# A change to a kernel

A Trainium2 kernel in raw Bass. Each change is traced through the code before it is run; then its result is given, and at the end why.

## The inputs

The reference program's inputs, by name, type and shape:

~~~text
x: float32 [4, 512, 512]
ctx_1024: float32 [4, 512, 256]
L0_xattn_in_proj_w: float32 [512, 256]
L0_xattn_conv_w: float32 [512, 1, 4]
L0_xattn_conv_b: float32 [512]
L0_xattn_x_proj_w: float32 [48, 512]
L0_xattn_dt_proj_w: float32 [512, 16]
L0_xattn_dt_proj_b: float32 [512]
L0_xattn_A_log: float32 [512, 16]
L0_xattn_D: float32 [512]
L0_ffn_gate_w: float32 [16, 512]
L0_ffn_sgate_w: float32 [1, 512]
L0_ffn_w13: float32 [16, 704, 512]
L0_ffn_w2: float32 [16, 512, 352]
L0_ffn_shared_gate_up_w: float32 [2816, 512]
L0_ffn_shared_down_w: float32 [512, 1408]
L1_xattn_in_proj_w: float32 [512, 256]
L1_xattn_conv_w: float32 [512, 4]
L1_xattn_conv_b: float32 [512]
L1_xattn_x_proj_w: float32 [48, 512]
L1_xattn_dt_proj_w: float32 [512, 16]
L1_xattn_dt_proj_b: float32 [512]
L1_xattn_A_log: float32 [512, 16]
L1_xattn_D: float32 [512]
L1_ffn_w_gate: float32 [2048, 512]
L1_ffn_w_up: float32 [2048, 512]
L1_ffn_w_down: float32 [512, 2048]
~~~

## The kernel

This version passes the check below. Parts that the changes do not touch are left out, as marked.

~~~python
import concourse.bass as bass
from concourse import mybir
from contextlib import ExitStack
F32 = mybir.dt.float32
F16 = mybir.dt.float16
BF16 = mybir.dt.bfloat16
I32 = mybir.dt.int32
U32 = mybir.dt.uint32
ALU = mybir.AluOpType
ACT = mybir.ActivationFunctionType
AX = mybir.AxisListType
ds = bass.ds
P = 128
B, L, H = 4, 512, 512
T = B * L
TT = T // P
DM = 256
DI, NS, DC, DR = 512, 16, 4, 16
KC = DI // P
HC = KC // 2
HK = H // P
E, TOPK, IE = 16, 4, 352
ISH = 1408
NSH = ISH // IE
CSH = ISH // P
TS = 256
NTS = T // TS
NU = NTS * CSH
# ... lines 29 to 32 left out
WE = 4 * 2 * IE + 3 * H
WC = HK * 2 * P + H
NEX = E + NSH
WS = 256.0
XS = 256.0
HS = 16.0
R = 4
WR = 3
IF = 2048
FC = IF // 512
FK = IF // P
STEPS = 2 * NS
EPS = 1e-5
ROUND = 12582912.0
ICH = [(0, 128), (128, 128), (256, 96)]
SHIFT = 2
# ... lines 49 to 51 left out
    first, end, out = (c - 2 * NSH) * P, IE - 2 * P, []
    at = first
# ... lines 54 to 60 left out
class Mem:
    def __init__(self, nc, ctx, tag):
        self.nc, self.ctx, self.tag, self.sems = nc, ctx, tag, []
    def sb(self, name, shape, dt=F32):
        return self.ctx.enter_context(self.nc.sbuf_tensor(f"{self.tag}_{name}", shape, dt))
    def ps(self, name, shape, dt=F32):
        return self.ctx.enter_context(self.nc.psum_tensor(f"{self.tag}_{name}", shape, dt))
    def sem(self, name):
        self.sems.append(self.ctx.enter_context(self.nc.semaphore(f"{self.tag}_{name}")))
        return self.sems[-1]
    def clear(self):
        with self.nc.Block() as block:
            @block.sync
            def _(sp):
                for s in self.sems:
                    sp.sem_clear(s)
class Ssm:
# ... lines 78 to 83 left out
        self.w_in = m.sb("w_in", [P, 2, DI])
        self.w_x = m.sb("w_x", [P, KC, 96 + DR])
        self.w_up = m.sb("w_up", [P, DI])
# ... lines 87 to 92 left out
        self.ident = m.sb("ident", [P, P])
# ... lines 94 to 100 left out
        self.hs = m.sb("hs", [P, R, HC, L])
# ... lines 102 to 115 left out
        self.loaded = m.sem("loaded")
# ... lines 117 to 131 left out
        self.q_rdy = m.sem("q_rdy")
        self.ln_rdy = m.sem("ln_rdy")
# ... lines 134 to 159 left out
        for dst, src in [(self.ident[:], d["ident"]), (self.sel[:], d["sel"][:, 0:NS if self.alone else 2 * NS, :]),
                         (self.w_in[:], d[f"w_in{l}"].rearrange("(k p) n -> p k n", p=P)),
                         (self.w_x[:], d[f"w_x{l}"].rearrange("(k p) n -> p k n", p=P)),
                         (self.w_up[96:96 + DR, :], d[f"w_up{l}"]),
                         (self.cw[:], d[f"cw{l}"].rearrange("(k p) n -> p k n", p=P)),
                         (self.cb[:], d[f"cb{l}"]), (self.db[:], d[f"db{l}"]), (self.Dv[:], d[f"D{l}"]),
# ... lines 166 to 231 left out
    def pe_sum(self, pe, s, j, last=False):
# ... lines 233 to 275 left out
        own = self.acc[:, h * HC:(h + 1) * HC, :]
        self.nc.scalar.activation(own, own, ACT.Exp, scale=-1.0).then_inc(self.e_rdy, 1)
    def act_ln(self, act, b, h):
        act.wait_ge(self.q_rdy, 2 * b + h + 1)
        own = self.tmp[:, h * HC:(h + 1) * HC, :]
        self.nc.scalar.activation(own, own, ACT.Ln, bias=1.0).then_inc(self.ln_rdy, 1)
# ... lines 282 to 299 left out
    def dve_start(self, dve):
        nc = self.nc
        dve.wait_ge(self.loaded, 160)
        for c in range(KC if self.alone else 0):
            nc.vector.tensor_scalar(self.diagD[:, c, :], self.ident[:], self.Dv[:, c:c + 1], None,
                                    ALU.mult).then_inc(self.diag_rdy, 1)
        nc.vector.memset(self.dA[:, :, :, 0:1], 0.0).then_inc(self.diag_rdy, 1)
        dve.sem_inc(self.bu_done, 1)
        dve.sem_inc(self.scan_done, self.ring)
# ... lines 309 to 318 left out
        V, q, part, rest, ps = self.nc.vector, 5 * b, self.bc3[:, b % self.dbl, :], self.low[64:96, :], self.bank_x()
# ... lines 320 to 329 left out
        V, e, t = self.nc.vector, self.acc[:, h * HC:(h + 1) * HC, :], self.tmp[:, h * HC:(h + 1) * HC, :]
# ... lines 331 to 335 left out
        V, own = self.nc.vector, slice(h * HC, (h + 1) * HC)
# ... lines 337 to 343 left out
        V, own = self.nc.vector, slice(h * HC, (h + 1) * HC)
# ... lines 345 to 368 left out
    def pool_y_init(self, pool, b):
        U = self.U[:, b % self.dbl, :, :]
# ... lines 371 to 375 left out
        Y = self.U[:, b % self.dbl, half * HC:(half + 1) * HC, :]
# ... lines 377 to 404 left out
        w_in = [m.sem(f"w_in{i}") for i in range(2)]
# ... lines 406 to 577 left out
            def _(pool):
                def low(j):
                    pool.wait_ge(ws_rdy, j + 1)
                    if j >= 2:
                        pool.wait_ge(w_out[j % 2], 32 * (j // 2))
                    nc.gpsimd.tensor_tensor(wlo[:, j % 2, :], wst[:, j % 2, :], whi[:, j % 2, :],
                                            ALU.subtract).then_inc(lo_rdy, 1)
                S.pool_start(pool)
                for at in EARLY:
                    low(chunk(-1, at))
                for s in range(NST):
                    b, _, _, at = place(s)
                    S.pool_step(pool, s, s % R)
                    if chunk(b, at) is not None:
                        low(chunk(b, at))
# ... lines 593 to 596 left out
        ident = m.sb("ident", [P, P])
        Y = m.sb("Y", [P, TT, L])
        xT = m.sb("xT", [P, 4, HK, P])
        st = m.sb("st", [P, 2, TT, 6])
        mv = m.sb("mv", [P, TT, 2])
        sd = m.sb("sd", [P, 2, TT])
        rstd = m.sb("rstd", [P, 2, TT])
        nmr = m.sb("nmr", [P, 2, TT])
        eps = m.sb("eps", [P, 1])
        G = m.sb("G", [P, TT, L])
        xn = m.sb("xn", [P, 4, H])
# ... lines 608 to 611 left out
        loaded = m.sem("loaded")
        y_in = [m.sem(f"y_in{i}") for i in range(B)]
        eps_rdy = m.sem("eps_rdy")
        st_rdy = m.sem("st_rdy")
        mv_rdy = m.sem("mv_rdy")
        sd_rdy = m.sem("sd_rdy")
        rs_rdy = m.sem("rs_rdy")
        ln_rdy = m.sem("ln_rdy")
        g_rdy = m.sem("g_rdy")
        yg_rdy = m.sem("yg_rdy")
        tr_rdy = m.sem("tr_rdy")
        x_rdy = m.sem("x_rdy")
        xn_rdy = m.sem("xn_rdy")
# ... lines 625 to 631 left out
            def _(sp):
                sp.dma_start(ident[:], d["ident"]).then_inc(loaded, 16)
                if l == 0:
                    sp.dma_start(wr[:], d["w_router"].rearrange("(k p) n -> p k n", p=P)).then_inc(loaded, 16)
                    for i in range(TT):
                        sp.wait_ge(xn_rdy, i + 1)
                        sp.dma_start(r["xn_d"][i * P:(i + 1) * P, :], xn[:, i % 4, :]).then_inc(xn_out[i % 4], 16)
                    for q in range(4):
                        sp.wait_ge(xn_out[q], 16 * TT // 4)
# ... lines 641 to 673 left out
                    nc.vector.scalar_tensor_tensor(out=nmr[:, 1, own], in0=r["mv"][:, own, 0], scalar=-1.0,
                                                   in1=rstd[:, 1, own], op0=ALU.mult, op1=ALU.mult).then_inc(ln_rdy, 1)
# ... lines 676 to 723 left out
            def _(pool):
                for i in range(TT):
                    pool.wait_ge(y_in[i // KC], 16)
                    pool.wait_ge(g_rdy, i + 1)
                    nc.gpsimd.tensor_tensor(Y[:, i, :], Y[:, i, :], G[:, i, :], ALU.mult).then_inc(yg_rdy, 1)
# ... lines 729 to 731 left out
                def y_transpose(b):
                    pe.wait_ge(yg_rdy, (b + 1) * KC)
                    for t in range(KC):
                        i = b * KC + t
                        if i >= 4:
                            pe.wait_ge(x_rdy, i - 3)
                        for c in range(KC):
                            tr = nc.tensor.transpose(pt[i % 4][:, c, :], Y[:, b * KC + c, t * P:(t + 1) * P], ident[:])
                        tr.then_inc(tr_rdy, 1)
# ... lines 741 to 764 left out
def routing(nc, d, r):
    with ExitStack() as ctx:
        m = Mem(nc, ctx, "rt")
        tri = m.sb("tri", [P, P])
        ones = m.sb("ones", [P, P])
# ... lines 770 to 789 left out
        pos = m.sb("pos", [P, TT, TOPK])
# ... lines 791 to 803 left out
        loaded = m.sem("loaded")
# ... lines 805 to 812 left out
        with nc.Block() as block:
# ... lines 814 to 830 left out
            def _(act):
                act.wait_ge(mx_rdy, 1)
                nc.scalar.activation(ex[:], ex[:], ACT.Exp).then_inc(e_rdy, 1)
                nc.scalar.activation(r["sig"][:], r["logit"][:, :, E], ACT.Sigmoid).then_inc(fin, 1)
            @block.vector
            def _(dve):
                n = [0]
                def own(ins):
                    ins.then_inc(step, 1)
                    n[0] += 1
                    dve.wait_ge(step, n[0])
# ... lines 842 to 885 left out
                V.tensor_copy(r["pos"][:], pos[:])
# ... lines 887 to 902 left out
                V.tensor_copy(r["first"][:], start[0:1, :])
# ... lines 904 to 906 left out
                dve.wait_ge(oh_used, TT * TOPK)
                own(V.tensor_copy(r["idx"][:], pi[:]))
            @block.tensor
            def _(pe):
                pe.wait_ge(loaded, 112)
                pe.wait_ge(m_rdy, 1)
                Mf = M[:].rearrange("p t e -> p (t e)")
                nc.tensor.matmul(pr_[:], tri[:], Mf, start=True, stop=True).then_inc(rk_rdy, 1)
                nc.tensor.matmul(pc[:], ones[:], Mf, start=True, stop=True).then_inc(rk_rdy, 1)
                G = TT * TOPK
                for g in range(G):
                    pe.wait_ge(oh_rdy, g + 1)
# ... lines 919 to 924 stand in the diff
        S = Ssm(nc, m, 1, d, dbl=1, ring=2, alone=False)
        ident = S.ident
        Wreg = r["Wreg"]
# ... lines 928 to 931 left out
        xtl = m.sb("xtl", [P, 2, HK, P], F16)
        hth = m.sb("hth", [P, 3, P], F16)
# ... lines 934 to 945 stand in the diff
        pg, pu, py = pgu[0][:, 0:IE], pgu[1][:, 0:IE], pys[0]
        ph = pys[1][:, 0:3 * P].rearrange("p (q n) -> p q n", q=3)
        w_in = m.sem("w_in")
# ... lines 949 to 959 left out
        s_dn = m.sem("s_dn")
        s_y = m.sem("s_y")
        xg_in = [m.sem(f"xg_in{i}") for i in range(2)]
        tx_rdy = m.sem("tx_rdy")
        xh_rdy = m.sem("xh_rdy")
        xl_rdy = m.sem("xl_rdy")
# ... lines 966 to 989 left out
        with nc.Block() as block:
# ... lines 991 to 1011 left out
            def _(pool):
                S.pool_start(pool)
                def fetch(g):
                    nc.gpsimd.indirect_dma_start(
                        out=xg[:, g % 2, :], out_offset=None, in_=r["xn_d"],
                        in_offset=bass.IndirectOffsetOnAxis(ap=r["idx"][:, g:g + 1], axis=0)).then_inc(xg_in[g % 2], 16)
                for slot in range(NU + NSTEP):
                    g = slot - NU
                    if g == -4:
                        pool.wait_ge(sx_tr, TT)
                        fetch(0)
                        fetch(1)
# ... lines 1024 to 1029 stand in the diff
                    s, half, n = step(b, at)
                    if at == PRO:
                        S.pool_y_init(pool, b)
                    else:
                        S.pool_add(pool, b, 1 - half, s - 1, (s - 1) % R)
                    S.pool_step(pool, s, s % R)
                    if at == PER - 1:
                        S.pool_add(pool, b, half, s, s % R)
            @block.tensor
            def _(pe):
# ... lines 1040 to 1094 left out
                def up(g, w, n, between):
                    pe.wait_ge(xl_rdy, g + 1)
                    pe.wait_ge(w_rdy, n)
                    for k in range(HK):
                        if k == 2:
                            between()
                        for xt, z in ((xth, 0), (xth, 1), (xtl, 0)):
                            for ps, o in ((pg, 0), (pu, IE)):
                                mm = nc.tensor.matmul(ps, xt[:, g % 2, k, :], w_of(w, z, P, k * 2 * IE + o, IE),
                                                      start=(k == 0 and z == 0 and xt is xth), stop=(k == HK - 1 and xt is xtl))
                    mm.then_inc(gu_rdy, 1)
# ... lines 1106 to 1109 left out
                for slot in range(NU + NSTEP):
# ... lines 1111 to 1124 left out
                    if g >= 0:
# ... lines 1126 to 1133 left out
                        if g >= 1:
# ... lines 1135 to 1140 stand in the diff
                        S.pe_in(pe, b, at)
# ... lines 1142 to 1161 left out
            def _(act):
# ... lines 1163 to 1200 left out
                for slot in range(NU + NSTEP):
# ... lines 1202 to 1242 left out
                        S.act_u(act, b)
# ... lines 1244 to 1249 stand in the diff
                    y_store(g)
                S.store_y(act, y_ssm, B - 1)
# ... lines 1252 to 1254 left out
            def _(dve):
                def sx_low(i):
# ... lines 1257 to 1259 left out
                    nc.vector.scalar_tensor_tensor(out=xsl[:, t % 2, :, own], in0=px[:], scalar=XS, in1=xsh[:, t % 2, :, own],
                                                   op0=ALU.mult, op1=ALU.subtract).then_inc(sx_lo, 1)
# ... lines 1262 to 1279 left out
                def x_lo(g):
                    dve.wait_ge(xh_rdy, g + 1)
                    nc.vector.scalar_tensor_tensor(out=xtl[:, g % 2, :, :], in0=px[:], scalar=XS, in1=xth[:, g % 2, :, :],
                                                   op0=ALU.mult, op1=ALU.subtract).then_inc(xl_rdy, 1)
# ... lines 1284 to 1288 left out
                def silu_up(g):
                    dve.wait_ge(sg_rdy, g + 1)
                    nc.vector.scalar_tensor_tensor(out=sg, in0=sg, scalar=1.0, in1=pg,
                                                   op0=ALU.add, op1=ALU.mult).then_inc(gt_rdy, 1)
                    dve.wait_ge(gt_rdy, g + 1)
                    nc.vector.scalar_tensor_tensor(out=hh, in0=pu, scalar=0.5 * HS / (XS * WS) ** 2, in1=sg,
# ... lines 1295 to 1300 stand in the diff
                for slot in range(NU + NSTEP):
                    g = slot - NU
# ... lines 1303 to 1319 left out
                    if g == 0:
# ... lines 1321 to 1330 stand in the diff
                        S.dve_split(dve, b)
                    if at in (7, 8):
                        S.dve_t(dve, b, at - 7)
                    if at in (8, 9):
                        S.dve_delta(dve, b, at - 8)
# ... lines 1336 to 1448 stand in the diff
        sx = m.sb("sx", [P, TT, 5])
        hm = m.sb("hm", [P, 2, FC])
        rnd = m.sb("rnd", [P, 1])
# ... lines 1452 to 1455 left out
        pg = [m.ps(f"pg{i}", [P, 512]) for i in range(2)]
# ... lines 1457 to 1466 stand in the diff
        xs_rdy = m.sem("xs_rdy")
        xr_rdy = m.sem("xr_rdy")
        xq_rdy = m.sem("xq_rdy")
        tx_rdy = m.sem("tx_rdy")
# ... lines 1471 to 1476 left out
        rnd_rdy = m.sem("rnd_rdy")
        hq_rdy = m.sem("hq_rdy")
        th_rdy = m.sem("th_rdy")
        hqT_rdy = m.sem("hqT_rdy")
# ... lines 1481 to 1494 stand in the diff
                n = [0]
                def own(ins):
# ... lines 1497 to 1508 stand in the diff
                    own(V.tensor_reduce(s[:, 0:1], xn[:, i % 2, :], AX.X, ALU.max, apply_absolute_value=True))
# ... lines 1510 to 1512 left out
                    V.reciprocal(s[:, 2:3], s[:, 1:2]).then_inc(xs_rdy, 1)
                def add(i):
# ... lines 1515 to 1523 stand in the diff
                        dve.wait_ge(sg_rdy, g + 1)
                        V.scalar_tensor_tensor(out=own_f, in0=pu[g % 2][:], scalar=sx[:, i, 4:5], in1=own_f,
                                               op0=ALU.mult, op1=ALU.mult).then_inc(gh_rdy, 1)
# ... lines 1527 to 1532 stand in the diff
                    own(V.tensor_scalar(s[:, 1:2], s[:, 0:1], 1.0 / 127.0, EPS, ALU.mult, ALU.add))
                    V.tensor_scalar(s[:, 3:4], s[:, 1:2], wsc[:, 2:3], None, ALU.mult)
                    V.reciprocal(s[:, 2:3], s[:, 1:2]).then_inc(s_rdy, 1)
# ... lines 1536 to 1539 left out
                    for a in range(2):
                        half = slice(a * IF // 2, (a + 1) * IF // 2)
                        dve.wait_ge(rnd_rdy, 2 * i + a + 1)
                        V.tensor_scalar(hq[:, i % 2, half], gg[:, i % 2, half], -ROUND, 127.0, ALU.add,
                                        ALU.min).then_inc(hq_rdy, 1)
                    if i:
                        add(i - 1)
# ... lines 1547 to 1560 stand in the diff
                    act.wait_ge(xs_rdy, i + 1)
                    nc.scalar.activation(xi, xi, ACT.Identity, bias=rnd[:], scale=sx[:, i, 2:3]).then_inc(xr_rdy, 1)
                def x_evac(i):
                    act.wait_ge(tx_rdy, i + 1)
                    nc.scalar.copy(xqT[:, i % 2, :, :], pt[0][:, 0:HK, :]).then_inc(xqT_rdy, 1)
                def h_evac(i, a):
# ... lines 1567 to 1579 stand in the diff
                        nc.scalar.activation(gg[:, i % 2, f * 512:(f + 1) * 512], pg[g % 2][:], ACT.Silu,
                                             scale=sx[:, i, 3:4]).then_inc(sg_rdy, 1)
                        if f == 0 and i + 1 < TT:
# ... lines 1583 to 1589 stand in the diff
                    act.wait_ge(s_rdy, i + 1)
                    for a in range(2):
                        half = gg[:, i % 2, a * IF // 2:(a + 1) * IF // 2]
# ... lines 1593 to 1609 stand in the diff
                        pe.wait_ge(hqT_rdy, 2 * (i - 2) + 1)
                    for k in range(HK):
                        tr = nc.tensor.transpose(pt[0][:, k, :], xq[:, i % 2, k * P:(k + 1) * P], ident[:])
                    tr.then_inc(tx_rdy, 1)
                def h_transpose(i, a):
# ... lines 1615 to 1619 left out
                    for k in range(8):
                        o = (8 * a + k) * P
                        tr = nc.tensor.transpose(pt[a][:, k, :], hq[:, i % 2, o:o + P], ident[:])
                    tr.then_inc(th_rdy, 1)
# ... lines 1624 to 1637 stand in the diff
                        if g >= 2:
                            pe.wait_ge(gh_rdy, g - 1)
                        for ps, w in ((pg, 0), (pu, 1)):
                            for k in range(HK):
                                mm = nc.tensor.matmul(ps[g % 2][:], xqT[:, i % 2, k, :], Wq[w][:, k, f * 512:(f + 1) * 512],
                                                      start=(k == 0), stop=(k == HK - 1))
# ... lines 1644 to 1649 stand in the diff
                        down(i - 1)
# ... lines 1651 to 1653 left out
def bass_program(nc, d, out):
# ... lines 1655 to 1658 left out
    y_ssm = nc.dram_tensor("y_ssm", (T, L), F32).ap()
    with ExitStack() as ctx:
        m = Mem(nc, ctx, "all")
        X = m.sb("X", [P, TT, H])
        ssm_first(nc, d, X, y_ssm)
# ... lines 1664 to 1669 stand in the diff
            "w8": m.sb("w8", [P, TT, 8]),
            "pos": m.sb("pos", [P, TT, TOPK], U32),
            "idx": m.sb("idx", [P, NSTEP], U32),
            "tab": m.sb("tab", [1, 2, NSTEP], I32),
            "first": m.sb("first", [1, E], I32),
# ... lines 1675 to 1677 left out
        with nc.sbuf_tensor("all_Wreg", [P, 2 * CSH * WC], F16) as Wreg:
# ... lines 1679 to 1689 stand in the diff
    c = np.ascontiguousarray
# ... lines 1691 to 1734 left out
        up = w13[e].reshape(2 * IE, HK, P).transpose(2, 1, 0)
# ... lines 1736 to 1752 left out
~~~

## The check

Each version is built for the chip and then run in the instruction-level simulator with its race detector on. The run must end, and the outputs must be finite and agree with the reference within bounds. A version can fail by a data race, a semaphore race, a deadlock, NaN or inf, wrong values, a read of memory that it has not written, or a refusal by the build. The simulator fills memory that was never written with NaN and refuses most reads of bytes that still belong to an earlier tile.

## Change 1, to the kernel above

~~~diff
--- before.py
+++ after.py
@@ -919,6 +919,96 @@
                     nc.tensor.matmul(pi[:], ohp[:, g % 4, :], ohs[:, g % 4, :], start=(g == 0),
                                      stop=(g == G - 1)).then_inc(oh_used, 1)
         m.clear()
+class Ternary:
+    N = 24
+    ABS, TOTAL, ROUNDS = 3, 36, 40
+    LEAD = 3
+    def __init__(self, nc, m, d, r, xs, rest, hs, px_of):
+        self.nc, self.r, self.px_of = nc, r, px_of
+        self.src = [d[n].rearrange("(k p) (h n) -> p k h n", p=P, h=2) for n in ("w_gate", "w_up")]
+        self.src.append(d["w_down"].rearrange("(g h k p) n -> p g h k n", h=2, k=2, p=P))
+        self.W = [xs[:, 0, :], xs[:, 1, :]] + [rest[:, i * IF:(i + 1) * IF].bitcast(F32) for i in range(2)]
+        flat = hs[:].rearrange("p a b c -> p (a b c)")
+        self.q = flat[:, 0:IF // 2].bitcast(BF16)
+        self.ones = m.sb("tones", [P, P])
+        self.sum = m.sb("tsum", [P, 3, 8])
+        self.tot = m.sb("ttot", [P, 3])
+        self.inv = m.sb("tinv", [P, 3])
+        self.rnd = m.sb("trnd", [P, 2])
+        self.w_in = [m.sem(f"tw_in{i}") for i in range(4)]
+        self.set_rdy = m.sem("tset_rdy")
+        self.abs_rdy = m.sem("tabs_rdy")
+        self.tot_rdy = m.sem("ttot_rdy")
+        self.all_rdy = m.sem("tall_rdy")
+        self.sc_rdy = m.sem("tsc_rdy")
+        self.up_rdy = m.sem("tup_rdy")
+        self.clip_rdy = m.sem("tclip_rdy")
+        self.q_rdy = m.sem("tq_rdy")
+        self.q_out = m.sem("tq_out")
+    def job(self, g):
+        for z, first, num, den in ((0, self.ABS, 3, 4), (1, self.ROUNDS, 2, 3)):
+            n = g - first
+            if n >= 0 and (n == 0 or n * num // den > (n - 1) * num // den) and n * num // den < self.N:
+                return z, n * num // den
+        return None
+    def act_load(self, act, j):
+        n, w = j % self.N, self.W[j % 4]
+        if j >= 4:
+            last = j - 4
+            if last < self.N:
+                act.wait_ge(self.abs_rdy, last + 1)
+            else:
+                act.wait_ge(self.q_rdy, last - self.N + 1)
+        z, k, h = n // 8, n % 8 // 2, n % 2
+        if z == 2:
+            w = w.rearrange("p (k n) -> p k n", k=2)
+        act.dma_start(w, self.src[z][:, k, h]).then_inc(self.w_in[j % 4], 16)
+    def act_abs(self, act, j):
+        act.wait_ge(self.w_in[j % 4], 16 * (j // 4 + 1))
+        if j:
+            act.wait_ge(self.abs_rdy, j)
+        self.nc.scalar.activation(self.q, self.W[j % 4], ACT.Abs,
+                                  accum_out=self.sum[:, j // 8, j % 8:j % 8 + 1]).then_inc(self.abs_rdy, 1)
+    def act_up(self, act, n):
+        j = self.N + n
+        act.wait_ge(self.w_in[j % 4], 16 * (j // 4 + 1))
+        if n == 0:
+            act.wait_ge(self.sc_rdy, 2)
+        w = self.W[j % 4]
+        self.nc.scalar.activation(w, w, ACT.Identity, bias=self.rnd[:, 0:1],
+                                  scale=self.inv[:, n // 8:n // 8 + 1]).then_inc(self.up_rdy, 1)
+    def pool_clip(self, pool, n):
+        w = self.W[(self.N + n) % 4]
+        pool.wait_ge(self.up_rdy, n + 1)
+        self.nc.gpsimd.tensor_scalar(w, w, ROUND + 1.0, ROUND - 1.0, ALU.min, ALU.max).then_inc(self.clip_rdy, 1)
+    def act_out(self, act, n):
+        act.wait_ge(self.clip_rdy, n + 1)
+        if n:
+            act.wait_ge(self.q_out, 16 * n)
+        self.nc.scalar.activation(self.q, self.W[(self.N + n) % 4], ACT.Identity,
+                                  bias=self.rnd[:, 1:2]).then_inc(self.q_rdy, 1)
+    def act_store(self, act, n):
+        z, k, h = n // 8, n % 8 // 2, n % 2
+        act.wait_ge(self.q_rdy, n + 1)
+        act.dma_start(self.r["wq_d"][z][:, k, h * IF // 2:(h + 1) * IF // 2], self.q).then_inc(self.q_out, 16)
+    def dve_start(self, dve):
+        self.nc.vector.memset(self.ones[:], 1.0).then_inc(self.set_rdy, 1)
+        self.nc.vector.memset(self.rnd[:, 0:1], ROUND).then_inc(self.set_rdy, 1)
+        self.nc.vector.memset(self.rnd[:, 1:2], -ROUND).then_inc(self.set_rdy, 1)
+    def dve_total(self, dve):
+        dve.wait_ge(self.abs_rdy, self.N)
+        self.nc.vector.reduce_sum(self.tot[:], self.sum[:], AX.X).then_inc(self.tot_rdy, 1)
+    def pe_total(self, pe):
+        pe.wait_ge(self.tot_rdy, 1)
+        pe.wait_ge(self.set_rdy, 3)
+        self.nc.tensor.matmul(self.px_of()[:, 0, 0:3], self.ones[:], self.tot[:], start=True, stop=True).then_inc(self.all_rdy, 1)
+        pe.wait_ge(self.sc_rdy, 1)
+    def dve_scale(self, dve):
+        V, wsc = self.nc.vector, self.r["wsc"]
+        dve.wait_ge(self.all_rdy, 1)
+        V.tensor_scalar(wsc[:], self.px_of()[:, 0, 0:3], 1.0 / (H * IF), EPS, ALU.mult, ALU.add).then_inc(self.sc_rdy, 1)
+        dve.wait_ge(self.sc_rdy, 1)
+        V.reciprocal(self.inv[:], wsc[:]).then_inc(self.sc_rdy, 1)
 def experts_and_ssm(nc, d, r, X, y_ssm):
     with ExitStack() as ctx:
         m = Mem(nc, ctx, "moe")
@@ -934,12 +1024,13 @@
         htl = m.sb("htl", [P, 3, P], F16)
         yo = m.sb("yo", [P, 2, H])
         sigs = m.sb("sigs", [P, TT])
-        xsh = m.sb("xsh", [P, 2, HK, TS], F16)
-        xsl = m.sb("xsl", [P, 2, HK, TS], F16)
+        xs_ = m.sb("xsp", [P, 2, 2 * HK * TS // 2])
+        xsh, xsl = [xs_[:, z, :].bitcast(F16).rearrange("p (t k n) -> p t k n", t=2, k=HK) for z in range(2)]
         sgs = m.sb("sgs", [P, 2, IE])
         sg, hh = sgs[:, 0, :], sgs[:, 1, :]
-        hsh = m.sb("hsh", [P, 3, TS], F16)
-        hsl = m.sb("hsl", [P, 3, TS], F16)
+        hs_ = m.sb("hsp", [P, 2, 3, TS], F16)
+        hsh, hsl = hs_[:, 0, :, :], hs_[:, 1, :, :]
+        Q = Ternary(nc, m, d, r, xs_, Wreg[:, WR * 2 * WE:], hs_, px_of=lambda: px)
         pgu = [m.ps(f"pgu{i}", [P, 512]) for i in range(2)]
         pys = [m.ps(f"pys{i}", [P, H]) for i in range(2)]
         px = m.ps("px", [P, HK, P])
@@ -1024,6 +1115,8 @@
                     if 0 <= g < NSTEP - 2:
                         pool.wait_ge(tx_rdy, g + 1)
                         fetch(g + 2)
+                    if g >= 0 and Q.job(g) and Q.job(g)[0] == 1:
+                        Q.pool_clip(pool, Q.job(g)[1])
                     b, at = entry(slot)
                     if at is None or at < PRO:
                         continue
@@ -1135,6 +1228,9 @@
                             h_transpose(g - 1)
                     else:
                         spread_b()
+                    if g == Q.TOTAL:
+                        pe.wait_ge(xl_rdy, g + 1)
+                        Q.pe_total(pe)
                     if -1 <= g < NSTEP - 1:
                         x_transpose(g + 1)
                     if at is not None and at < KC:
@@ -1244,6 +1340,24 @@
                     if at in (6, 7):
                         for c in range(2):
                             S.act_z(act, b, 2 * (at - 6) + c)
+                    if g == 1:
+                        act.wait_ge(s_dn, NU)
+                        for j in range(Q.LEAD):
+                            Q.act_load(act, j)
+                    job = Q.job(g) if g >= 0 else None
+                    if g >= 1 and Q.job(g - 1) and Q.job(g - 1)[0] == 1:
+                        Q.act_out(act, Q.job(g - 1)[1])
+                    if job:
+                        z, j = job
+                        if z == 0:
+                            Q.act_abs(act, j)
+                        else:
+                            Q.act_up(act, j)
+                    if g >= 2 and Q.job(g - 2) and Q.job(g - 2)[0] == 1:
+                        Q.act_store(act, Q.job(g - 2)[1])
+                    if job and z * Q.N + j + Q.LEAD < 2 * Q.N:
+                        Q.act_load(act, z * Q.N + j + Q.LEAD)
+                act.wait_ge(Q.q_out, 16 * Q.N)
                 h_hi(NSTEP - 1)
                 for g in range(NSTEP - 2, NSTEP):
                     y_evac(g)
@@ -1295,6 +1409,7 @@
                                                    op0=ALU.mult, op1=ALU.mult).then_inc(hh_rdy, 1)
                 nc.vector.tensor_scalar(sigs[:], r["sig"][:], 1.0 / (HS * WS), None, ALU.mult).then_inc(sg_scl, 1)
                 S.dve_start(dve)
+                Q.dve_start(dve)
                 dve.wait_ge(sg_scl, 1)
                 sx_low(0)
                 sx_low(1)
@@ -1321,10 +1436,14 @@
                         sh_y(NTS - 1)
                     if g >= 1:
                         h_lo(g - 1)
+                    if g == Q.TOTAL:
+                        Q.dve_scale(dve)
                     if -1 <= g < NSTEP - 1:
                         x_lo(g + 1)
                     if g >= 0:
                         silu_up(g)
+                    if g == Q.TOTAL - 1:
+                        Q.dve_total(dve)
                     if at is not None and at < KC:
                         S.dve_conv(dve, b, at)
                     if at == 6:
@@ -1336,113 +1455,24 @@
                         S.dve_du(dve, b, at - 8)
                 h_lo(NSTEP - 1)
         m.clear()
-def combine(nc, d, r, X, Wq, wsc):
-    with ExitStack() as ctx:
-        m = Mem(nc, ctx, "comb")
-        NR = 8
-        NP = 3 * 4
-        yr = m.sb("yr", [P, NR, H])
-        W = m.sb("W", [P, NP, IF])
-        ones = m.sb("ones", [P, P])
-        wsum = m.sb("wsum", [P, 3, 4])
-        wtot = m.sb("wtot", [P, 3])
-        inv = m.sb("inv", [P, 3])
-        rnd = m.sb("rnd", [P, 2])
-        pa = m.ps("pa", [P, 4])
-        got = [m.sem(f"got{i}") for i in range(NR)]
-        used = m.sem("used")
-        w_in = [m.sem(f"w_in{i}") for i in range(NP)]
-        ones_in = m.sem("ones_in")
-        abs_rdy = m.sem("abs_rdy")
-        tot_rdy = m.sem("tot_rdy")
-        all_rdy = m.sem("all_rdy")
-        sc_rdy = m.sem("sc_rdy")
-        rnd_rdy = m.sem("rnd_rdy")
-        up_rdy = m.sem("up_rdy")
-        clip_rdy = m.sem("clip_rdy")
-        wq_rdy = m.sem("wq_rdy")
-        src = [d[n].rearrange("(k p) n -> k p n", p=P)[k] for n in ("w_gate", "w_up") for k in range(4)]
-        src += [d["w_down"].rearrange("(g k p) n -> g p k n", k=4, p=P)[k] for k in range(4)]
-        with nc.Block() as block:
-            @block.sync
-            def _(sp):
-                sp.dma_start(ones[:], d["ones"]).then_inc(ones_in, 16)
-                for n in range(NP):
-                    dst = W[:, n, :] if n < 8 else W[:, n, :].rearrange("p (k n) -> p k n", k=4)
-                    sp.dma_start(dst, src[n]).then_inc(w_in[n], 16)
-            @block.gpsimd
-            def _(pool):
-                for g in range(TT * TOPK):
-                    i, k = g // TOPK, g % TOPK
-                    if g >= NR:
-                        pool.wait_ge(used, g - NR + 1)
-                    nc.gpsimd.indirect_dma_start(
-                        out=yr[:, g % NR, :], out_offset=None, in_=r["y_d"],
-                        in_offset=bass.IndirectOffsetOnAxis(ap=r["pos"][:, i, k:k + 1], axis=0)).then_inc(got[g % NR], 16)
-            @block.tensor
-            def _(pe):
-                pe.wait_ge(ones_in, 16)
-                pe.wait_ge(tot_rdy, 1)
-                nc.tensor.matmul(pa[:, 0:3], ones[:], wtot[:], start=True, stop=True).then_inc(all_rdy, 1)
-            @block.scalar
-            def _(act):
-                def up(n):
-                    nc.scalar.activation(W[:, n, :], W[:, n, :], ACT.Identity, bias=rnd[:, 0:1],
-                                         scale=inv[:, n // 4:n // 4 + 1]).then_inc(up_rdy, 1)
-                act.wait_ge(rnd_rdy, 2)
-                act.wait_ge(sc_rdy, 2)
-                up(0)
-                for n in range(NP):
-                    if n + 1 < NP:
-                        up(n + 1)
-                    act.wait_ge(clip_rdy, n + 1)
-                    nc.scalar.activation(Wq[n // 4][:, n % 4, :], W[:, n, :], ACT.Identity,
-                                         bias=rnd[:, 1:2]).then_inc(wq_rdy, 1)
-            @block.vector
-            def _(dve):
-                V = nc.vector
-                V.memset(rnd[:, 0:1], ROUND).then_inc(rnd_rdy, 1)
-                V.memset(rnd[:, 1:2], -ROUND).then_inc(rnd_rdy, 1)
-                def magnitude(n):
-                    dve.wait_ge(w_in[n], 16)
-                    V.tensor_reduce(wsum[:, n // 4, n % 4:n % 4 + 1], W[:, n, :], AX.X, ALU.add,
-                                    apply_absolute_value=True).then_inc(abs_rdy, 1)
-                def total():
-                    dve.wait_ge(abs_rdy, NP)
-                    V.reduce_sum(wtot[:], wsum[:], AX.X).then_inc(tot_rdy, 1)
-                def scales():
-                    dve.wait_ge(all_rdy, 1)
-                    V.tensor_scalar(wsc[:], pa[:, 0:3], 1.0 / (H * IF), EPS, ALU.mult, ALU.add).then_inc(sc_rdy, 1)
-                    dve.wait_ge(sc_rdy, 1)
-                    V.reciprocal(inv[:], wsc[:]).then_inc(sc_rdy, 1)
-                def clip(n):
-                    dve.wait_ge(up_rdy, n + 1)
-                    V.tensor_scalar(W[:, n, :], W[:, n, :], ROUND + 1.0, ROUND - 1.0, ALU.min, ALU.max).then_inc(clip_rdy, 1)
-                for g in range(TT * TOPK):
-                    i, k = g // TOPK, g % TOPK
-                    dve.wait_ge(got[g % NR], 16 * (g // NR + 1))
-                    if k:
-                        dve.wait_ge(used, g)
-                    V.scalar_tensor_tensor(out=X[:, i, :], in0=yr[:, g % NR, :], scalar=r["w8"][:, i, k:k + 1],
-                                           in1=X[:, i, :], op0=ALU.mult, op1=ALU.add).then_inc(used, 1)
-                    if 1 <= g <= NP:
-                        magnitude(g - 1)
-                    if g == NP:
-                        total()
-                    if g == NP + 2:
-                        scales()
-                    if NP + 4 <= g < 4 * NP + 4 and g % 3 == 1:
-                        clip((g - NP - 4) // 3)
-        m.clear()
-def quant_ffn(nc, d, r, X, Wq, wsc, out):
+def tail(nc, d, r, X, y_ssm, out):
     with ExitStack() as ctx:
         m = Mem(nc, ctx, "ffn")
+        NR = 16
+        Wq = [m.sb(f"Wq{i}", [P, 4, IF], BF16) for i in range(3)]
+        wsc = r["wsc"]
+        yr = m.sb("yr", [P, NR, H])
+        Y = m.sb("Y", [P, 2, KC, L])
+        G = m.sb("G", [P, 2, KC, L])
         ident = m.sb("ident", [P, P], BF16)
+        ident_f = m.sb("ident_f", [P, P])
         eps = m.sb("eps", [P, 1])
-        mv = r["mv"]
-        sd = m.sb("sd", [P, TT])
-        rstd = m.sb("rstd", [P, TT])
-        nmr = m.sb("nmr", [P, TT])
+        warm = m.sb("warm", [P, 1])
+        st = m.sb("st", [P, 2, TT, 6])
+        mv = m.sb("mv", [P, 2, TT, 2])
+        sd = m.sb("sd", [P, 2, TT])
+        rstd = m.sb("rstd", [P, 2, TT])
+        nmr = m.sb("nmr", [P, 2, TT])
         xn = m.sb("xn", [P, 2, H])
         xq = m.sb("xq", [P, 2, H], BF16)
         xqT = m.sb("xqT", [P, 2, HK, P], BF16)
@@ -1457,10 +1487,27 @@
         pu = [m.ps(f"pu{i}", [P, 512]) for i in range(2)]
         pt = [m.ps(f"pt{i}", [P, 8, P], BF16) for i in range(2)]
         pd = m.ps("pd", [P, H])
+        py = m.ps("py", [P, KC, P])
         loaded = m.sem("loaded")
+        w_in = [m.sem(f"w_in{i}") for i in range(3)]
+        y_in = [m.sem(f"y_in{i}") for i in range(B)]
+        got = [m.sem(f"got{i}") for i in range(NR)]
+        used = m.sem("used")
+        c_st = m.sem("c_st")
+        c_mv = m.sem("c_mv")
+        c_sd = m.sem("c_sd")
+        c_rs = m.sem("c_rs")
+        c_ln = m.sem("c_ln")
+        g_rdy = m.sem("g_rdy")
+        yg_rdy = m.sem("yg_rdy")
+        tr_rdy = m.sem("tr_rdy")
+        xa_rdy = m.sem("xa_rdy")
+        a_st = m.sem("a_st")
+        a_mv = m.sem("a_mv")
+        a_sd = m.sem("a_sd")
+        a_rs = m.sem("a_rs")
+        a_ln = m.sem("a_ln")
         eps_rdy = m.sem("eps_rdy")
-        sd_rdy = m.sem("sd_rdy")
-        ln_rdy = m.sem("ln_rdy")
         step = m.sem("step")
         xn_rdy = m.sem("xn_rdy")
         rnd_set = m.sem("rnd_set")
@@ -1481,14 +1528,81 @@
         dn_rdy = m.sem("dn_rdy")
         x_rdy = m.sem("x_rdy")
         o_out = m.sem("o_out")
+        COMBINED = {0: (5, 6, 7), 1: (8,), 2: (9,), 3: (10, 11), 4: (12,), 5: (13,), 6: (14,), 7: (15,)}
+        FETCHED = {0: (9,), 1: (10, 11), 2: (12,), 3: (13,), 4: (14,), 5: (15,)}
+        GATED = {(1, 2): 0, (1, 3): 1, (2, 0): 2, (2, 1): 3}
+        def gate_at(b, t, f):
+            first = (1, 0) if b == 0 else (0, 2)
+            if b + 1 < B and t == first[0] and 0 <= f - first[1] < 2:
+                return [(b + 1) * KC + 2 * (f - first[1]) + j for j in range(2)]
+            return []
+        def root_at(b, t, f):
+            return b + 1 < B and (t, f) == ((0, 3) if b == 0 else (0, 1))
+        ybank = [py] + [p[:].rearrange("p (k t) -> p k t", k=KC) for p in (pg[0], pg[1], pu[0])]
+        def y_bank(i):
+            return ybank[i] if i < KC else py
         with nc.Block() as block:
             @block.sync
             def _(sp):
+                def load_y(b):
+                    sp.dma_start(Y[:, b % 2, :, :], y_ssm[b * L:(b + 1) * L, :].rearrange("(k p) t -> p k t", p=P))\
+                      .then_inc(y_in[b], 16)
                 sp.dma_start(ident[:], d["ident_bf"]).then_inc(loaded, 16)
-                for i in range(TT):
+                sp.dma_start(ident_f[:], d["ident"]).then_inc(loaded, 16)
+                load_y(0)
+                sp.wait_ge(used, 2 * TOPK)
+                for z in range(2):
+                    sp.dma_start(Wq[z][:], r["wq_d"][z]).then_inc(w_in[z], 16)
+                load_y(1)
+                sp.dma_start(Wq[2][:], r["wq_d"][2]).then_inc(w_in[2], 16)
+                for b in range(2, B):
+                    sp.wait_ge(tr_rdy, KC * (b - 1))
+                    load_y(b)
+                    for i in range(KC * (b - 2), KC * (b - 1)):
+                        sp.wait_ge(x_rdy, i + 1)
+                        sp.dma_start(out[i * P:(i + 1) * P, :], X[:, i, :]).then_inc(o_out, 16)
+                for i in range(KC * (B - 2), TT):
                     sp.wait_ge(x_rdy, i + 1)
                     sp.dma_start(out[i * P:(i + 1) * P, :], X[:, i, :]).then_inc(o_out, 16)
                 sp.wait_ge(o_out, 16 * TT)
+            @block.gpsimd
+            def _(pool):
+                def fetch(i):
+                    for k in range(TOPK):
+                        g = i * TOPK + k
+                        if g >= NR:
+                            pool.wait_ge(used, g - NR + 1)
+                        nc.gpsimd.indirect_dma_start(
+                            out=yr[:, g % NR, :], out_offset=None, in_=r["y_d"],
+                            in_offset=bass.IndirectOffsetOnAxis(ap=r["pos"][:, i, k:k + 1], axis=0)).then_inc(got[g % NR], 16)
+                def y_gate(i):
+                    b, t = divmod(i, KC)
+                    if t == 0:
+                        pool.wait_ge(y_in[b], 16)
+                    pool.wait_ge(g_rdy, i + 1)
+                    y = Y[:, b % 2, t, :]
+                    nc.gpsimd.tensor_tensor(y, y, G[:, b % 2, t, :], ALU.mult).then_inc(yg_rdy, 1)
+                def x_clip(i):
+                    pool.wait_ge(xr_rdy, i + 1)
+                    if i >= 2:
+                        pool.wait_ge(tx_rdy, i - 1)
+                    nc.gpsimd.tensor_scalar(xq[:, i % 2, :], xn[:, i % 2, :], -ROUND, 127.0, ALU.add,
+                                            ALU.min).then_inc(xq_rdy, 1)
+                for i in range(KC + 1):
+                    fetch(i)
+                for i in range(KC):
+                    y_gate(i)
+                for i in range(KC + 1, 2 * KC + 1):
+                    fetch(i)
+                for i in range(TT):
+                    b, t = divmod(i, KC)
+                    if i + 1 < TT:
+                        x_clip(i + 1)
+                    for f in range(FC):
+                        for j in gate_at(b, t, f):
+                            y_gate(j)
+                    for j in FETCHED.get(i, ()):
+                        fetch(j)
             @block.vector
             def _(dve):
                 V = nc.vector
@@ -1497,12 +1611,36 @@
                     ins.then_inc(step, 1)
                     n[0] += 1
                     dve.wait_ge(step, n[0])
-                V.memset(rnd[:], ROUND).then_inc(rnd_set, 1)
-                V.memset(eps[:], EPS).then_inc(eps_rdy, 1)
-                dve.wait_ge(sd_rdy, 1)
-                own(V.reciprocal(rstd[:], sd[:]))
-                V.scalar_tensor_tensor(out=nmr[:], in0=mv[:, :, 0], scalar=-1.0, in1=rstd[:], op0=ALU.mult,
-                                       op1=ALU.mult).then_inc(ln_rdy, 1)
+                def weighted(i, k):
+                    g = i * TOPK + k
+                    dve.wait_ge(got[g % NR], 16 * (g // NR + 1))
+                    if k:
+                        dve.wait_ge(used, g)
+                    V.scalar_tensor_tensor(out=X[:, i, :], in0=yr[:, g % NR, :], scalar=r["w8"][:, i, k:k + 1],
+                                           in1=X[:, i, :], op0=ALU.mult, op1=ALU.add).then_inc(used, 1)
+                def combined(i):
+                    dve.wait_ge(used, (i + 1) * TOPK)
+                    V.bn_stats(st[:, 0, i, :], X[:, i, :]).then_inc(c_st, 1)
+                    dve.wait_ge(c_st, i + 1)
+                    V.bn_aggr(mv[:, 0, i, :], st[:, 0, i, :]).then_inc(c_mv, 1)
+                def combine(i):
+                    for k in range(TOPK):
+                        weighted(i, k)
+                    combined(i)
+                def norm(q, b, sd_in, rs, ln):
+                    at = slice(b * KC, (b + 1) * KC)
+                    dve.wait_ge(sd_in, b + 1)
+                    V.reciprocal(rstd[:, q, at], sd[:, q, at]).then_inc(rs, 1)
+                    dve.wait_ge(rs, b + 1)
+                    V.scalar_tensor_tensor(out=nmr[:, q, at], in0=mv[:, q, at, 0], scalar=-1.0, in1=rstd[:, q, at],
+                                           op0=ALU.mult, op1=ALU.mult).then_inc(ln, 1)
+                def gated(i):
+                    dve.wait_ge(tr_rdy, i + 1)
+                    V.tensor_tensor(X[:, i, :], X[:, i, :], y_bank(i)[:].rearrange("p k t -> p (k t)"), ALU.add).then_inc(xa_rdy, 1)
+                    dve.wait_ge(xa_rdy, i + 1)
+                    V.bn_stats(st[:, 1, i, :], X[:, i, :]).then_inc(a_st, 1)
+                    dve.wait_ge(a_st, i + 1)
+                    V.bn_aggr(mv[:, 1, i, :], st[:, 1, i, :]).then_inc(a_mv, 1)
                 def x_scale(i):
                     s = sx[:, i, :]
                     dve.wait_ge(xn_rdy, i + 1)
@@ -1515,9 +1653,21 @@
                     dve.wait_ge(dn_rdy, i + 1)
                     V.scalar_tensor_tensor(out=X[:, i, :], in0=pd[:], scalar=sh[:, i, 3:4], in1=X[:, i, :],
                                            op0=ALU.mult, op1=ALU.add).then_inc(x_rdy, 1)
+                V.memset(rnd[:], ROUND).then_inc(rnd_set, 1)
+                V.memset(eps[:], EPS).then_inc(eps_rdy, 1)
+                for i in range(KC):
+                    combine(i)
+                norm(0, 0, c_sd, c_rs, c_ln)
+                combine(KC)
+                for i in range(KC):
+                    gated(i)
+                norm(1, 0, a_sd, a_rs, a_ln)
                 x_scale(0)
+                dve.wait_ge(xr_rdy, 1)
+                V.tensor_scalar(xq[:, 0, :], xn[:, 0, :], -ROUND, 127.0, ALU.add, ALU.min).then_inc(xq_rdy, 1)
                 x_scale(1)
                 for i in range(TT):
+                    b, t = divmod(i, KC)
                     dve.wait_ge(xs_rdy, i + 1)
                     for f in range(FC):
                         g, own_f = i * FC + f, gg[:, i % 2, f * 512:(f + 1) * 512]
@@ -1527,6 +1677,21 @@
                         dve.wait_ge(gh_rdy, g + 1)
                         V.tensor_reduce(hm[:, i % 2, f:f + 1], own_f, AX.X, ALU.max,
                                         apply_absolute_value=True).then_inc(mx_rdy, 1)
+                        tiles = COMBINED.get(i, ())
+                        if len(tiles) == 3:
+                            if f < 3:
+                                combine(tiles[f])
+                        else:
+                            for j in tiles:
+                                weighted(j, f)
+                                if f == TOPK - 1:
+                                    combined(j)
+                        if root_at(b, t, f):
+                            norm(0, b + 1, c_sd, c_rs, c_ln)
+                        if b + 1 < B and (t, f) in GATED:
+                            gated((b + 1) * KC + GATED[t, f])
+                        if b + 1 < B and (t, f) == (2, 2):
+                            norm(1, b + 1, a_sd, a_rs, a_ln)
                     s = sh[:, i, :]
                     dve.wait_ge(mx_rdy, (i + 1) * FC)
                     own(V.reduce_max(s[:, 0:1], hm[:, i % 2, :], AX.X))
@@ -1547,14 +1712,25 @@
                 add(TT - 1)
             @block.scalar
             def _(act):
-                act.wait_ge(eps_rdy, 1)
-                nc.scalar.activation(sd[:], mv[:, :, 1], ACT.Sqrt, bias=eps[:]).then_inc(sd_rdy, 1)
-                act.wait_ge(ln_rdy, 1)
+                def root(q, b, mv_in, sd_out):
+                    at = slice(b * KC, (b + 1) * KC)
+                    act.wait_ge(mv_in, (b + 1) * KC)
+                    nc.scalar.activation(sd[:, q, at], mv[:, q, at, 1], ACT.Sqrt, bias=eps[:]).then_inc(sd_out, 1)
+                def gate_of(i):
+                    b, t = divmod(i, KC)
+                    if t == 0:
+                        act.wait_ge(c_ln, b + 1)
+                        if b >= 2:
+                            act.wait_ge(yg_rdy, (b - 1) * KC)
+                    nc.scalar.activation(G[:, b % 2, t, :], X[:, i, :], ACT.Silu, bias=nmr[:, 0, i:i + 1],
+                                         scale=rstd[:, 0, i:i + 1]).then_inc(g_rdy, 1)
                 def layernorm(i):
+                    if i % KC == 0:
+                        act.wait_ge(a_ln, i // KC + 1)
                     if i >= 2:
                         act.wait_ge(xq_rdy, i - 1)
-                    nc.scalar.activation(xn[:, i % 2, :], X[:, i, :], ACT.Identity, bias=nmr[:, i:i + 1],
-                                         scale=rstd[:, i:i + 1]).then_inc(xn_rdy, 1)
+                    nc.scalar.activation(xn[:, i % 2, :], X[:, i, :], ACT.Identity, bias=nmr[:, 1, i:i + 1],
+                                         scale=rstd[:, 1, i:i + 1]).then_inc(xn_rdy, 1)
                 def x_round(i):
                     xi = xn[:, i % 2, :]
                     act.wait_ge(xn_rdy, i + 1)
@@ -1567,13 +1743,23 @@
                     act.wait_ge(th_rdy, 2 * i + a + 1)
                     nc.scalar.copy(hqT[:, i % 2, 8 * a:8 * a + 8, :], pt[a][:]).then_inc(hqT_rdy, 1)
                 act.wait_ge(rnd_set, 1)
+                act.wait_ge(eps_rdy, 1)
+                nc.scalar.activation(warm[:], eps[:], ACT.Sqrt)
+                root(0, 0, c_mv, c_sd)
+                for i in range(KC):
+                    gate_of(i)
+                nc.scalar.activation(warm[:], eps[:], ACT.Sqrt)
+                root(1, 0, a_mv, a_sd)
                 layernorm(0)
                 layernorm(1)
                 x_round(0)
                 x_evac(0)
                 for i in range(TT):
+                    b, t = divmod(i, KC)
                     for f in range(FC):
                         g = i * FC + f
+                        if b + 1 < B and (t, f) == (2, 2):
+                            root(1, b + 1, a_mv, a_sd)
                         act.wait_ge(gu_rdy, g + 1)
                         if i >= 2:
                             act.wait_ge(hq_rdy, 2 * (i - 1))
@@ -1583,7 +1769,11 @@
                             x_round(i + 1)
                         if i and f in (1, 2):
                             h_evac(i - 1, f - 1)
-                        if f == 2 and i + 2 < TT:
+                        if root_at(b, t, f):
+                            root(0, b + 1, c_mv, c_sd)
+                        for j in gate_at(b, t, f):
+                            gate_of(j)
+                        if f == 3 and i + 2 < TT:
                             layernorm(i + 2)
                     if i + 1 < TT:
                         x_evac(i + 1)
@@ -1593,17 +1783,17 @@
                         nc.scalar.activation(half, half, ACT.Identity, bias=rnd[:], scale=sh[:, i, 2:3]).then_inc(rnd_rdy, 1)
                 for a in range(2):
                     h_evac(TT - 1, a)
-            @block.gpsimd
-            def _(pool):
-                for i in range(TT):
-                    pool.wait_ge(xr_rdy, i + 1)
-                    if i >= 2:
-                        pool.wait_ge(tx_rdy, i - 1)
-                    nc.gpsimd.tensor_scalar(xq[:, i % 2, :], xn[:, i % 2, :], -ROUND, 127.0, ALU.add,
-                                            ALU.min).then_inc(xq_rdy, 1)
             @block.tensor
             def _(pe):
-                pe.wait_ge(loaded, 16)
+                pe.wait_ge(loaded, 32)
+                def y_transpose(i):
+                    b, t = divmod(i, KC)
+                    pe.wait_ge(yg_rdy, (b + 1) * KC)
+                    if i >= KC:
+                        pe.wait_ge(xa_rdy, i)
+                    for c in range(KC):
+                        tr = nc.tensor.transpose(y_bank(i)[:, c, :], Y[:, b % 2, c, t * P:(t + 1) * P], ident_f[:])
+                    tr.then_inc(tr_rdy, 1)
                 def x_transpose(i):
                     pe.wait_ge(xq_rdy, i + 1)
                     if i >= 2:
@@ -1624,14 +1814,21 @@
                 def down(i):
                     if i:
                         pe.wait_ge(x_rdy, i)
+                    else:
+                        pe.wait_ge(w_in[2], 16)
                     for k in range(FK):
                         if k % 8 == 0:
                             pe.wait_ge(hqT_rdy, 2 * i + k // 8 + 1)
                         mm = nc.tensor.matmul(pd[:], hqT[:, i % 2, k, :], Wq[2][:, k // 4, (k % 4) * H:(k % 4 + 1) * H],
                                               start=(k == 0), stop=(k == FK - 1))
                     mm.then_inc(dn_rdy, 1)
+                for i in range(KC):
+                    y_transpose(i)
                 x_transpose(0)
+                for z in range(2):
+                    pe.wait_ge(w_in[z], 16)
                 for i in range(TT):
+                    b, t = divmod(i, KC)
                     pe.wait_ge(xqT_rdy, i + 1)
                     for f in range(FC):
                         g = i * FC + f
@@ -1644,6 +1841,8 @@
                         mm.then_inc(gu_rdy, 1)
                         if i and f in (1, 2):
                             h_transpose(i - 1, f - 1)
+                        if b + 1 < B and (t, f) in GATED:
+                            y_transpose((b + 1) * KC + GATED[t, f])
                     if i + 1 < TT:
                         x_transpose(i + 1)
                     if i:
@@ -1664,6 +1863,8 @@
         r = {
             "xn_d": nc.dram_tensor("xn_d", (T, H), F32).ap(),
             "y_d": nc.dram_tensor("y_d", (NSLOT, H), F32).ap(),
+            "wq_d": nc.dram_tensor("wq_d", (3, P, 4, IF), BF16).ap(),
+            "wsc": m.sb("wsc", [P, 3]),
             "mv": m.sb("mv", [P, TT, 2]),
             "logit": m.sb("logit", [P, TT, E + 1]),
             "sig": m.sb("sig", [P, TT]),
@@ -1679,11 +1880,7 @@
             r["Wreg"] = Wreg
             routing(nc, d, r)
             experts_and_ssm(nc, d, r, X, y_ssm)
-        Wq = [m.sb(f"Wq{i}", [P, 4, IF], BF16) for i in range(3)]
-        wsc = m.sb("wsc", [P, 3])
-        combine(nc, d, r, X, Wq, wsc)
-        gate(nc, 1, d, X, y_ssm, r)
-        quant_ffn(nc, d, r, X, Wq, wsc, out)
+        tail(nc, d, r, X, y_ssm, out)
 def layouts(inputs):
     import numpy as np
     a = {k: np.asarray(v) for k, v in inputs.items()}
~~~

### Trace

1. The diff, hunk by hunk.
   - New class `Ternary`: four fp32 staging tiles `W[0..3]`, carved from `xs` and the end of `Wreg`. A bf16 tile `q` is carved from `hs`. It adds `tones`, `tsum`, `ttot`, `tinv`, `trnd`, and semaphores `tw_in0..3`, `tset_rdy`, `tabs_rdy`, `ttot_rdy`, `tall_rdy`, `tsc_rdy`, `tup_rdy`, `tclip_rdy`, `tq_rdy`, `tq_out`.
   - `experts_and_ssm`: `xsh`/`xsl` become views of `xsp`, `hsh`/`hsl` views of `hsp`, and `Q` is built.
   - gpsimd loop: `pool_clip`. Tensor loop: `pe_total` at g = 36. Scalar loop: loads, `act_abs`, `act_up`, `act_out`, `act_store`. Vector: `Q.dve_start`, `dve_scale` at g = 36, `dve_total` at g = 35.
   - `combine` and the last `gate` call go. `quant_ffn` becomes `tail`, with `Wq` loaded from DRAM `wq_d`, a 16-deep `yr` ring, `Y`, `G`, bank `py`, and interleaved combine, gate and norm steps.
   - `bass_program`: `wq_d` and `wsc` enter `r`, and `tail` is called.

2. Shapes and sizes. `xs` is [P, 2, 1024] fp32. One half read as fp16 holds 2048 elements = 2·4·256, as the rearrange needs. `Wreg` holds 2·11·1536 = 33792 fp16. `WR * 2 * WE` = 3·2·4352 = 26112, so the rest holds 7680, and two tiles of 2048 fp16 fit. `hs` flattens to 1536 fp16 and `q` takes 1024. A gate or up load is [P, 1024] and a down load is [P, 2, 512] into 1024 columns. All of these agree.

3. Is the down layout right? The row is g·512 + h·256 + k·128 + p, stored at `wq_d[2][:, g, h*1024 + k*512 + n]`. The reader uses `Wq[2][:, k // 4, (k % 4) * H ...]`, and chunk k % 4 equals 2h + k. The layout matches.

4. Reuse of the shared expert's buffers. At g = 1 `act.wait_ge(s_dn, NU)` precedes the first loads. The lines that increment `s_dn` are left out. If it counts finished shared down units, all PE reads of `xsp` and `hsp` are over, because matmuls complete in program order.

5. Schedule of `job`. For z = 0, n = g − 3 and the index is n·3//4: g = 3 gives 0, g = 4 none, g = 5, 6, 7 give 1, 2, 3, and g = 34 gives 23. For z = 1, n = g − 40 and the index is n·2//3: g = 40 gives 0, g = 41 gives 0 again, so none, g = 42 gives 1, g = 43 gives 2, g = 44 none, g = 45 gives 3, g = 46 gives 4, and g = 75 gives 23. The z = 0 branch yields at least 27 for g ≥ 40, so it never returns there.

6. The loads. Loads 0, 1, 2 are issued at g = 1. Job (0, j) loads j + 3 and waits `abs_rdy` ≥ j, which `act_abs(j-1)` gives. Job (1, n) loads n + 27 and, for n ≥ 1, waits `q_rdy` ≥ n. `act_out(n-1)` has already been issued, since it comes a step after its job or earlier in the same step. Each `w_in` semaphore has one DMA in flight, because the next load to a tile follows its consumer. The waits 16·(j//4+1) are exact.

7. The total. `dve_total` at g = 35 waits `abs_rdy` ≥ 24, and the last Abs is issued at g = 34. `pe_total` at g = 36 waits `xl_rdy` ≥ 37, which `x_lo(36)` supplies in the vector step g = 35. It also waits `set_rdy` ≥ 3. `px` is rewritten by the next transpose only after `pe.wait_ge(self.sc_rdy, 1)`. `dve_scale` stands before `x_lo(37)` on the vector queue. No cycle here, and `px` has one user at a time.

8. The rounding of unit 0. At g = 40 `act_up(0)` waits `sc_rdy` ≥ 2, and `act_load(27)` waits `abs_rdy` ≥ 24, which also orders the last Abs write of `q` before `act_out(0)`. At g = 41 `act_out(0)` waits `clip_rdy` ≥ 1. The gpsimd queue issues `pool_clip(0)` at g = 40. At g = 42 `act_store(0)` is issued and `q_out` will reach 16.

9. Do output and store stay in step when two jobs lie in adjacent slots? The scalar loop's order within a step is `Q.act_out(act, Q.job(g - 1)[1])`, then `act_abs` or `act_up`, then `Q.act_store(act, Q.job(g - 2)[1])`, then a load.
   - g = 42: job(41) is None, so no output. `act_up(1)`, then `act_store(0)`.
   - g = 43: job(42) = (1, 1), so `act_out(1)` waits `clip_rdy` ≥ 2 and `q_out` ≥ 16. Store 0 meets that. Then `act_up(2)`. job(41) is None, so no store.
   - g = 44: job(43) = (1, 2), so `act_out(2)` comes first. It runs `act.wait_ge(self.q_out, 16 * n)` with n = 2, hence 32. Only store 0 has been issued, so `q_out` is 16. Store 1 belongs to job(42) and is issued at g = 44, after this wait, on the same queue.

10. Can anything else raise `q_out`? Its only increment is in `act_store`, called only from the scalar loop. The wait sits on the scalar queue ahead of the DMA it waits for. The Trainium skill's DMA page puts a DMA's semaphore waits on the issuing sequencer before dispatch, so a DMA later in that queue cannot start. The wait never ends. The loop reaches g = 44: job indices run to g = 75 and stores to g = 77, and 2048·4/128 = 64 full tiles alone exceed 44, though the line defining `NSTEP` is left out. The other engines then stop at their waits on scalar results such as `xh_rdy`.

11. Could something fail earlier? The new operands are legal: gpsimd touches only SBUF in `pool_clip`, the matmul writes fp32 PSUM, and Abs writes bf16 SBUF with an fp32 [P, 1] accumulator. `tsum` is never cleared, and whether `accum_out` overwrites is not stated by the skill. A straight output is the ordinary use. The SBUF total of `experts_and_ssm` cannot be formed, and its growth is under 1 KiB.

12. `tail`, briefly. Its PSUM is 2 + 2 + 2 + 1 + 1 = 8 banks. The larger SBUF tiles come to about 186 KiB with `X`, below 208. The two `warm` writes carry no semaphore, but they come long after the stopping point.

13. Weighing. The cycle at g = 44 depends on no timing: `act_out(2)` needs store 1, which stands behind it on the scalar queue. The `accum_out` question and the unseen `s_dn` lines are only possibilities. The forecast is a hang in `experts_and_ssm`, with `tq_out` held at 16 against a wait for 32.

Verdict before the run: it deadlocks (chance of passing: 3 in 100).

### Result

The version deadlocked.

~~~text
DeadlockException: Deadlock detected!
simulate(): machine quiescent with 19 timeline(s) still parked — deadlock:
  core 0 I-18998: parked on SemWait { wait: SyncWait { sync_type: semaphore, id: 139, ant_name: Some("moe_htl_rdy"), wait_mode: sem_ge_imm, wait_value: Some(45), wait_reg: None }, receive_overhead_ns: 12 }
  core 0 I-27732: parked on SemWait { wait: SyncWait { sync_type: semaphore, id: 246, ant_name: Some("moe_tq_out"), wait_mode: sem_ge_imm, wait_value: Some(32), wait_reg: None }, receive_overhead_ns: 8 }
  core 0 I-30396: parked on SemWait { wait: SyncWait { sync_type: semaphore, id: 140, ant_name: Some("moe_hth_rdy"), wait_mode: sem_ge_imm, wait_value: Some(45), wait_reg: None }, receive_overhead_ns: 7 }
[cut]
~~~

## Trying a fix

Steps 9 and 10 found it: `moe_tq_out` waits for 32 (I-27732); the 45 waits follow; the message is cut. The store must precede `act_out`. `tail` repeats it: at i = 3, `weighted(11, 1)` awaits `used` 45 after 43 increments, so tiles must run whole.

~~~diff
--- before.py
+++ after.py
@@ -1346,4 +1346,6 @@
                             Q.act_load(act, j)
                     job = Q.job(g) if g >= 0 else None
+                    if g >= 2 and Q.job(g - 2) and Q.job(g - 2)[0] == 1:
+                        Q.act_store(act, Q.job(g - 2)[1])
                     if g >= 1 and Q.job(g - 1) and Q.job(g - 1)[0] == 1:
                         Q.act_out(act, Q.job(g - 1)[1])
@@ -1354,6 +1356,4 @@
                         else:
                             Q.act_up(act, j)
-                    if g >= 2 and Q.job(g - 2) and Q.job(g - 2)[0] == 1:
-                        Q.act_store(act, Q.job(g - 2)[1])
                     if job and z * Q.N + j + Q.LEAD < 2 * Q.N:
                         Q.act_load(act, z * Q.N + j + Q.LEAD)
@@ -1679,6 +1679,6 @@
                                         apply_absolute_value=True).then_inc(mx_rdy, 1)
                         tiles = COMBINED.get(i, ())
-                        if len(tiles) == 3:
-                            if f < 3:
+                        if len(tiles) > 1:
+                            if f < len(tiles):
                                 combine(tiles[f])
                         else:
~~~

At g = 44 store 1 is now issued before `act_out(2)` waits for 32, and its own wait on `q_rdy` is met by `act_out(1)` at g = 43. In `tail`, tiles 10 and 11 raise `used` in index order, as the waits and the `yr` ring assume. No buffer or semaphore is added. The risk is that `tail` has never run, and that the loop must reach g = 77 for the last store; passing is likelier than not. Chance of passing: 77 in 100.

The patched version passed the check.

The run confirms both reorderings together; neither edit was run alone, and the patched version was not run on a chip. It cures the fault and keeps the change's design, giving up only the spreading of tiles 10 and 11 over four `f` steps. "tiles must run whole" is too strong for one step: what `used` needs is index order, which may cross `f` steps.

## Why change 1 failed

Where the instruction that meets a wait is issued on the same in-order queue as the wait, it must stand before the wait. The rule comes from the code's order, and the Trainium skill's DMA page agrees: a DMA's semaphore waits happen on the issuing sequencer before dispatch. A chip would hang too. Before the change, `combine` wrote `Wq` directly, with no store to wait for, and raised `used` in the order of `g`.

The trace in hindsight. The forecast was right, and step 9 decided it; step 10 closed it by finding no other increment of `q_out`.

Step 12 passed over a second hang in `tail`, which follows from the count of `used`. It was never run by itself, since the first hang comes earlier; the second edit removes it in the patched version.

The patched version settles, for the check, the doubts on `s_dn`, `accum_out`, space and `warm`. Step 4 and the `NSTEP` remark rested on left-out lines. Step 10 named `xh_rdy` as an example of where the others stop; the printed lines show `hth_rdy` and `htl_rdy` instead.

To carry over. When pipelined jobs are unevenly spaced, as by integer division, trace the loop body over adjacent slots that both hold a job, and check that each wait stands after every issue on its own queue that it needs. Where a wait counts a running total, as `used` does, recount it for every interleaved order.
